# A change to a kernel

A Trainium2 kernel in Tile. Each change is traced through the code before it is run; then its result is given, and at the end why.

## The kernel

This version passes the check below. Parts that the changes do not touch are left out, as marked.

~~~python
from contextlib import ExitStack
import concourse.bass as bass
import concourse.tile as tile
from concourse import mybir
from concourse.masks import make_identity
from concourse._compat import with_exitstack
FP = mybir.dt.float32
BF = mybir.dt.bfloat16
F8 = mybir.dt.float8e4
U8 = mybir.dt.uint8
U32 = mybir.dt.uint32
AF = mybir.ActivationFunctionType
ALU = mybir.AluOpType
AX = mybir.AxisListType
PSUM = bass.MemoryType.PSUM
P = 128
MAGIC = 12582912.0
NEG = -1.0e30
LN_EPS = 1e-5
Q_EPS = 1e-5
@with_exitstack
def flamingo_kernel(
# ... lines 23 to 47 left out
):
    nc = tc.nc
    B, S, D = x.shape
    M = mem.shape[1]
    E = wgT.shape[0]
    F = w1.shape[2]
    NT = S // P
    NK = D // P
    NM = M // P
    NF = F // P
    NH = 16
    HD = D // NH
    CAP = S // E
    HALF = 512
    def pool(stack, name, bufs=1, side=None, space=None):
        kw = {"name": name, "bufs": bufs}
        if side is not None:
            kw["side"] = side
        if space is not None:
            kw["space"] = space
        return stack.enter_context(tc.tile_pool(**kw))
    const = pool(ctx, "const")
    xpool = pool(ctx, "xres")
    ident = const.tile([P, P], FP, tag="ident", name="ident")
    make_identity(nc, ident)
    ident_bf = const.tile([P, P], BF, tag="ident_bf", name="ident_bf")
    nc.vector.tensor_copy(ident_bf, ident)
    ones = const.tile([P, P], FP, tag="ones", name="ones")
    nc.gpsimd.memset(ones, 1.0)
    magic = const.tile([P, 1], FP, tag="magic", name="magic")
    nc.gpsimd.memset(magic, MAGIC)
    iota_e = const.tile([P, E], FP, tag="iota_e", name="iota_e")
    for e in range(E):
        nc.gpsimd.memset(iota_e[:, e : e + 1], float(e))
    xs = []
    for b in range(B):
        xt = xpool.tile([P, NT, D], FP, tag=f"x{b}", name=f"x{b}")
        xs.append(xt)
    gates = const.tile([P, 4], FP, tag="gates", name="gates")
    graw = const.tile([P, 4], FP, tag="graw", name="graw")
# ... lines 88 to 92 left out
    rT = const.tile([P, NK, E], FP, tag="rT", name="rT")
    nc.gpsimd.dma_start(out=rT, in_=routerT.rearrange("(k p) e -> p k e", p=P))
    bq_t = const.tile([P, NK], FP, tag="bq", name="bq_t")
    nc.gpsimd.dma_start(out=bq_t, in_=bq)
    bk_t = const.tile([P, NK], FP, tag="bk", name="bk_t")
    nc.gpsimd.dma_start(out=bk_t, in_=bk)
    bv_t = const.tile([P, D], FP, tag="bv", name="bv_t")
    nc.gpsimd.dma_start(out=bv_t, in_=bv.to_broadcast([P, D]))
    bo_t = const.tile([P, D], FP, tag="bo", name="bo_t")
    nc.gpsimd.dma_start(out=bo_t, in_=bo.to_broadcast([P, D]))
    b1_t = const.tile([P, E, NF], FP, tag="b1", name="b1_t")
    nc.gpsimd.dma_start(out=b1_t, in_=b1)
    stat = pool(ctx, "stat", bufs=3)
    def ln_stats(b, tag):
        mv = stat.tile([P, NT, 2], FP, tag="mv", name=f"mv_{tag}_{b}")
        for j in range(NT):
            bn = stat.tile([P, 6], FP, tag="bn", name=f"bn_{tag}_{b}_{j}")
            nc.vector.bn_stats(bn, xs[b][:, j, :])
            nc.vector.bn_aggr(mv[:, j, :], bn)
        ve = stat.tile([P, NT], FP, tag="ve", name=f"ve_{tag}_{b}")
        nc.vector.tensor_scalar(ve, mv[:, :, 1], LN_EPS, None, ALU.add)
        s0 = stat.tile([P, NT], FP, tag="s0", name=f"s0_{tag}_{b}")
        nc.scalar.activation(s0, ve, AF.Sqrt)
        r0 = stat.tile([P, NT], FP, tag="r0", name=f"r0_{tag}_{b}")
        nc.vector.reciprocal(r0, s0)
        q0 = stat.tile([P, NT], FP, tag="q0", name=f"q0_{tag}_{b}")
        nc.vector.tensor_tensor(q0, ve, r0, ALU.mult)
        s1 = stat.tile([P, NT], FP, tag="s1", name=f"s1_{tag}_{b}")
        nc.vector.tensor_tensor(s1, s0, q0, ALU.add)
        s2 = stat.tile([P, NT], FP, tag="s2", name=f"s2_{tag}_{b}")
        nc.vector.tensor_scalar(s2, s1, 0.5, None, ALU.mult)
        rstd = stat.tile([P, NT], FP, tag=f"rstd{b}", name=f"rstd_{tag}_{b}", bufs=2)
        nc.vector.reciprocal(rstd, s2)
        mean = stat.tile([P, NT], FP, tag=f"mean{b}", name=f"mean_{tag}_{b}", bufs=2)
        nc.vector.tensor_copy(mean, mv[:, :, 0])
        return mean, rstd
    def normalise(dst, b, j, mean, rstd):
        nc.vector.tensor_scalar(
            dst, xs[b][:, j, :], mean[:, j : j + 1], rstd[:, j : j + 1],
            ALU.subtract, ALU.mult,
        )
    def evacuate(i, dst, src):
        if i % 2:
            nc.vector.tensor_copy(dst, src)
        else:
            nc.scalar.copy(dst, src)
    tern_stack = ctx.enter_context(ExitStack())
    ternp = pool(tern_stack, "tern", side="right")
    tern = {}
    wmean = ternp.tile([P, 3, E], FP, tag="wmean", name="wmean")
    def quantise_weight(k, e, rawp, psp):
        src = (wgT, wuT, wdT)[k]
        raw = rawp.tile([P, NK, D], FP, tag="raw", name=f"raw_{k}_{e}")
        nc.gpsimd.dma_start(out=raw, in_=src[e].rearrange("(c p) f -> p c f", p=P))
        rawf = raw.rearrange("p c f -> p (c f)")
        asum = stat.tile([P, 1], FP, tag="asum", name=f"asum_{k}_{e}")
        nc.vector.tensor_reduce(asum, rawf, AX.X, ALU.add, apply_absolute_value=True)
        tot = psp.tile([P, 512], FP, tag="tot", name=f"tot_{k}_{e}")
        nc.tensor.matmul(tot[:, 0:1], lhsT=ones, rhs=asum, start=True, stop=True)
        m = wmean[:, k, e : e + 1]
        nc.vector.tensor_scalar(m, tot[:, 0:1], 1.0 / (D * D), Q_EPS, ALU.mult, ALU.max)
        sw = stat.tile([P, 1], FP, tag="sw", name=f"sw_{k}_{e}")
        nc.vector.reciprocal(sw, m)
        nc.vector.tensor_scalar(rawf, rawf, sw, 1.0, ALU.mult, ALU.min)
        nc.vector.tensor_scalar(rawf, rawf, -1.0, MAGIC, ALU.max, ALU.add)
        t = ternp.tile([P, NK, D], F8, tag=f"t_{k}_{e}", name=f"t_{k}_{e}")
        nc.scalar.activation(
            t.rearrange("p c f -> p (c f)"), rawf, AF.Copy, bias=-MAGIC, saturate=False
        )
        tern[k, e] = t
    with ExitStack() as st:
        rawp = pool(st, "raw", bufs=2)
        memp = pool(st, "mem")
        wk = pool(st, "a_work", bufs=2)
        ps_s = pool(st, "a_ps_s", bufs=2, space=PSUM)
        ps_t = pool(st, "a_ps_t", bufs=2, space=PSUM)
        ps_o = pool(st, "a_ps_o", bufs=1, space=PSUM)
        scale0 = 1.0 / float(D) ** 0.5
        todo = [(k, e) for e in range(E) for k in range(3)]
        per_tile = -(-len(todo) // (B * NT))
        def load_batch(b):
            nc.sync.dma_start(out=xs[b], in_=x[b].rearrange("(t p) d -> p t d", p=P))
            memT_t = memp.tile([P, NK, M], FP, tag="memT", name=f"memT_{b}", bufs=2)
            nc.sync.dma_start(out=memT_t, in_=memT[b].rearrange("(k p) m -> p k m", p=P))
            mem_t = memp.tile([P, NM, D], FP, tag="mem", name=f"mem_{b}")
            nc.sync.dma_start(out=mem_t, in_=mem[b].rearrange("(c p) d -> p c d", p=P))
            mk8 = wk.tile([P, M], U8, tag="mk8", name=f"mk8_{b}")
            nc.sync.dma_start(out=mk8, in_=mask[b : b + 1, :].to_broadcast([P, M]))
            bias = wk.tile([P, M], FP, tag="mbias", name=f"mbias_{b}")
            nc.vector.tensor_scalar(bias, mk8, -1.0, -NEG / scale0, ALU.add, ALU.mult)
            valid = stat.tile([P, 1], FP, tag="valid", name=f"valid_{b}")
            nc.vector.tensor_reduce(valid, mk8, AX.X, ALU.max)
            gv = stat.tile([P, 1], FP, tag="gv", name=f"gv_{b}")
            nc.vector.tensor_tensor(gv, valid, gate_x0, ALU.mult)
            return memT_t, mem_t, bias, gv
        for b in range(B):
            memT_t, mem_t, bias, gv = load_batch(b)
            mean, rstd = ln_stats(b, "a")
            def scores(j):
                xn = wk.tile([P, D], FP, tag="xn", name=f"a_xn_{b}_{j}")
                normalise(xn, b, j, mean, rstd)
                tp = ps_t.tile([P, NK, P], FP, tag="tp", name=f"a_tp_{b}_{j}")
                for k in range(NK):
                    nc.tensor.transpose(tp[:, k, :], xn[:, bass.ts(k, P)], ident)
                xnT = wk.tile([P, NK, P], FP, tag="xnT", name=f"a_xnT_{b}_{j}")
                nc.scalar.copy(xnT, tp)
                s_ps = ps_s.tile([P, M], FP, tag="s", name=f"a_s_{b}_{j}")
                for n in range(M // HALF):
                    for k in range(NK):
                        nc.tensor.matmul(
                            s_ps[:, bass.ts(n, HALF)], lhsT=xnT[:, k, :],
                            rhs=memT_t[:, k, bass.ts(n, HALF)],
                            start=(k == 0), stop=(k == NK - 1),
                        )
                pr = wk.tile([P, M], FP, tag="pr", name=f"a_pr_{b}_{j}")
                mx = stat.tile([P, 1], FP, tag="mx", name=f"a_mx_{b}_{j}")
                nc.vector.tensor_tensor_reduce(
                    out=pr, in0=s_ps, in1=bias, scale=scale0, scalar=-3.0e38,
                    op0=ALU.add, op1=ALU.max, accum_out=mx,
                )
                nmx = stat.tile([P, 1], FP, tag="nmx", name=f"a_nmx_{b}_{j}")
                nc.vector.tensor_scalar(nmx, mx, -1.0, None, ALU.mult)
                rs = stat.tile([P, 1], FP, tag="rs", name=f"a_rs_{b}_{j}")
                nc.scalar.activation(pr, pr, AF.Exp, bias=nmx, accum_out=rs)
                rr = stat.tile([P, 1], FP, tag="rr", name=f"a_rr_{b}_{j}")
                nc.vector.reciprocal(rr, rs)
                co = stat.tile([P, 1], FP, tag="co", name=f"a_co_{b}_{j}")
                nc.vector.tensor_tensor(co, rr, gv, ALU.mult)
                return pr, co
            def readout(j, pr, co):
                prT = wk.tile([P, NM, P], FP, tag="prT", name=f"a_prT_{b}_{j}")
                for h in range(NM // 4):
                    tp = ps_t.tile([P, 4, P], FP, tag="tp", name=f"a_tp2_{b}_{j}_{h}")
                    for c in range(4):
                        nc.tensor.transpose(
                            tp[:, c, :], pr[:, bass.ts(h * 4 + c, P)], ident
                        )
                    evacuate(h, prT[:, bass.ts(h, 4), :], tp)
                o_ps = ps_o.tile([P, D], FP, tag="o", name=f"a_o_{b}_{j}")
                for c in range(NM):
                    nc.tensor.matmul(
                        o_ps, lhsT=prT[:, c, :], rhs=mem_t[:, c, :],
                        start=(c == 0), stop=(c == NM - 1),
                    )
                nc.vector.scalar_tensor_tensor(
                    xs[b][:, j, :], o_ps, co, xs[b][:, j, :], ALU.mult, ALU.add
                )
            pending = None
            for j in range(NT):
                now = (j, *scores(j))
                for _ in range(per_tile):
                    if todo:
                        quantise_weight(*todo.pop(0), rawp, ps_o)
                if pending is not None:
                    readout(*pending)
                pending = now
            readout(*pending)
    w3_stack = ctx.enter_context(ExitStack())
    w3p = pool(w3_stack, "w3")
    proj = []
    for name, w in (("q", WqT), ("k", WkT), ("v", WvT), ("o", WoT)):
        t = w3p.tile([P, NK, D], FP, tag=f"w{name}", name=f"w_{name}")
        nc.sync.dma_start(out=t, in_=w.rearrange("(k p) o -> p k o", p=P))
        proj.append(t)
    wq_t, wk_t, wv_t, wo_t = proj
    with ExitStack() as st:
        wk = pool(st, "b_work", bufs=2)
        ps_t = pool(st, "b_ps_t", bufs=2, space=PSUM)
        ps_1 = pool(st, "b_ps_1", bufs=1, space=PSUM)
        def spread(src, diag, tag, t):
            dst = wk.tile([P, NK, E, P], BF, tag=tag, name=f"{tag}_{t}")
            for i in range(NK):
                tp = ps_t.tile([P, E, P], FP, tag="tp", name=f"tp_{tag}_{t}_{i}")
                for n in range(2):
                    nc.tensor.matmul(
                        tp[:, bass.ts(n, E // 2), :], lhsT=src[:, bass.ts(i, P)],
                        rhs=diag[:, bass.ts(n, E // 2), :], start=True, stop=True,
                    )
                evacuate(i, dst[:, i], tp)
            return dst
        def up(t, mean, rstd):
            b, j = divmod(t, NT)
            xn = wk.tile([P, D], FP, tag="xn", name=f"b_xn_{t}")
            normalise(xn, b, j, mean, rstd)
            tp = ps_t.tile([P, E, P], FP, tag="tp", name=f"b_tp_{t}")
            for k in range(NK):
                nc.tensor.transpose(tp[:, k, :], xn[:, bass.ts(k, P)], ident)
            xnT = wk.tile([P, NK, P], FP, tag="xnT", name=f"b_xnT_{t}")
            nc.scalar.copy(xnT, tp[:, 0:NK, :])
            lg_ps = ps_1.tile([P, 512], FP, tag="lg", name=f"b_lgp_{t}")
            for k in range(NK):
                nc.tensor.matmul(
                    lg_ps[:, 0:E], lhsT=xnT[:, k, :], rhs=rT[:, k, :],
                    start=(k == 0), stop=(k == NK - 1),
                )
            lg = stat.tile([P, E], FP, tag="lg", name=f"b_lg_{t}")
            nc.vector.tensor_copy(lg, lg_ps[:, 0:E])
            m8 = stat.tile([P, 8], FP, tag="m8", name=f"b_m8_{t}")
            nc.vector.max(m8, lg)
            i8 = stat.tile([P, 8], U32, tag="i8", name=f"b_i8_{t}")
            nc.vector.max_index(i8, m8, lg)
            idx = stat.tile([P, 1], FP, tag="idx", name=f"b_idx_{t}")
            nc.vector.tensor_copy(idx, i8[:, 0:1])
            oh = stat.tile([P, E], FP, tag="oh", name=f"b_oh_{t}")
            nc.vector.tensor_scalar(oh, iota_e, idx, None, ALU.is_equal)
            diag = wk.tile([P, E, P], BF, tag="diag", name=f"b_diag_{t}")
            nc.gpsimd.tensor_tensor(
                diag,
                ident_bf.unsqueeze(1).to_broadcast([P, E, P]),
                oh.unsqueeze(2).to_broadcast([P, E, P]),
                ALU.mult,
            )
            ws3 = stat.tile([P, 3, E], FP, tag="ws3", name=f"b_ws3_{t}")
            nc.vector.tensor_tensor(
                ws3, wmean, oh.unsqueeze(1).to_broadcast([P, 3, E]), ALU.mult
            )
            ws = stat.tile([P, 3], FP, tag="ws", name=f"b_ws_{t}")
            nc.vector.tensor_reduce(ws, ws3, AX.X, ALU.add)
            am = stat.tile([P, 1], FP, tag="am", name=f"b_am_{t}")
            nc.vector.tensor_reduce(am, xn, AX.X, ALU.max, apply_absolute_value=True)
            amc = stat.tile([P, 1], FP, tag="amc", name=f"b_amc_{t}")
            nc.vector.tensor_scalar(amc, am, Q_EPS, None, ALU.max)
            ra = stat.tile([P, 1], FP, tag="ra", name=f"b_ra_{t}")
            nc.vector.reciprocal(ra, amc)
            sx = stat.tile([P, 1], FP, tag="sx", name=f"b_sx_{t}")
            nc.vector.tensor_scalar(sx, ra, 127.0, None, ALU.mult)
            xz = wk.tile([P, D], FP, tag="xz", name=f"b_xz_{t}")
            nc.vector.tensor_scalar(xz, xn, sx, MAGIC, ALU.mult, ALU.add)
            xi = wk.tile([P, D], BF, tag="xi", name=f"b_xi_{t}")
            nc.vector.tensor_scalar(xi, xz, -MAGIC, 127.0, ALU.add, ALU.min)
            xm = spread(xi, diag, "xm", t)
            g_ps = ps_1.tile([P, D], FP, tag="g", name=f"b_g_{t}")
            u_ps = ps_1.tile([P, D], FP, tag="u", name=f"b_u_{t}")
            for e in range(E):
                for i in range(NK):
                    first, last = e == 0 and i == 0, e == E - 1 and i == NK - 1
                    nc.tensor.matmul(
                        g_ps, lhsT=xm[:, i, e, :], rhs=tern[0, e][:, i, :],
                        start=first, stop=last,
                    )
                    nc.tensor.matmul(
                        u_ps, lhsT=xm[:, i, e, :], rhs=tern[1, e][:, i, :],
                        start=first, stop=last,
                    )
            r = wk.tile([P, D], FP, tag="r", name=f"b_r_{t}")
            nc.scalar.activation(r, g_ps, AF.Relu)
            h = wk.tile([P, D], FP, tag="h", name=f"b_h_{t}")
            nc.vector.tensor_tensor(h, u_ps, r, ALU.mult)
            nc.vector.tensor_tensor(h, h, r, ALU.mult)
            hm = stat.tile([P, 1], FP, tag="hm", name=f"b_hm_{t}")
            nc.vector.tensor_reduce(hm, h, AX.X, ALU.max, apply_absolute_value=True)
            sc2 = stat.tile([P, 2], FP, tag="sc2", name=f"b_sc2_{t}")
            nc.vector.tensor_scalar(sc2, ws[:, 0:2], amc, 1.0 / 127.0, ALU.mult, ALU.mult)
            c1 = stat.tile([P, 1], FP, tag="c1", name=f"b_c1_{t}")
            nc.vector.tensor_scalar(
                c1, sc2[:, 1:2], sc2[:, 0:1], sc2[:, 0:1], ALU.mult, ALU.mult
            )
            hc = stat.tile([P, 1], FP, tag="hc", name=f"b_hc_{t}")
            nc.vector.tensor_scalar(hc, hm, c1, Q_EPS, ALU.mult, ALU.max)
            rh = stat.tile([P, 1], FP, tag="rh", name=f"b_rh_{t}")
            nc.vector.reciprocal(rh, hc)
            kh = stat.tile([P, 1], FP, tag="kh", name=f"b_kh_{t}")
            nc.vector.tensor_scalar(kh, rh, 127.0, c1, ALU.mult, ALU.mult)
            hz = wk.tile([P, D], FP, tag="hz", name=f"b_hz_{t}")
            nc.scalar.activation(hz, h, AF.Identity, bias=magic, scale=kh)
            hi = wk.tile([P, D], BF, tag="hi", name=f"b_hi_{t}")
            nc.vector.tensor_scalar(hi, hz, -MAGIC, 127.0, ALU.add, ALU.min)
            cd = stat.tile([P, 1], FP, tag="cd", name=f"b_cd_{t}")
            nc.vector.tensor_scalar(cd, hc, 1.0 / 127.0, ws[:, 2:3], ALU.mult, ALU.mult)
            cg = stat.tile([P, 1], FP, tag="cg", name=f"b_cg_{t}")
            nc.vector.tensor_tensor(cg, cd, gate_f0, ALU.mult)
            return hi, diag, cg
        def down(t, hi, diag, cg):
            b, j = divmod(t, NT)
            hm = spread(hi, diag, "hmask", t)
            y_ps = ps_1.tile([P, D], FP, tag="y", name=f"b_y_{t}")
            for e in range(E):
                for i in range(NK):
                    nc.tensor.matmul(
                        y_ps, lhsT=hm[:, i, e, :], rhs=tern[2, e][:, i, :],
                        start=(e == 0 and i == 0), stop=(e == E - 1 and i == NK - 1),
                    )
            nc.vector.scalar_tensor_tensor(
                xs[b][:, j, :], y_ps, cg, xs[b][:, j, :], ALU.mult, ALU.add
            )
        pending = None
        for t in range(B * NT):
            if t % NT == 0:
                mean, rstd = ln_stats(t // NT, "b")
            now = (t, *up(t, mean, rstd))
            if pending is not None:
                down(*pending)
            pending = now
        down(*pending)
    tern_stack.close()
    with ExitStack() as st:
        big = pool(st, "c_big")
        wk = pool(st, "c_work", bufs=2)
        ps_s = ps_t = pool(st, "c_ps_r", bufs=7, space=PSUM)
        ps_o = pool(st, "c_ps_o", bufs=1, space=PSUM)
        scale1 = 1.0 / float(HD) ** 0.5
        ET = mybir.EngineType
        st.enter_context(
            tc.manual_schedule(engines={ET.PE, ET.Activation, ET.DVE, ET.Pool})
        )
        NG = B * NK
        U = 16
        AHEAD = 21
        LAG = 4
        ones_bf = big.tile([P, P], BF, tag="ones_bf", name="c_ones_bf")
        nc.gpsimd.memset(ones_bf, 1.0)
        pieces = []
        for i in range(2):
            t = big.tile([P, NT, 4, HD], BF, tag=f"pc{i}", name=f"c_pc_{i}")
            nc.gpsimd.memset(t, 0.0)
            pieces.append(t)
        memT_of, kT_of, qT_of, v_of, oT_of = {}, {}, {}, {}, {}
        mxn_of, mT_of, e_of, acc_of, ou_of, rec_of = {}, {}, {}, {}, {}, {}
        stats_of, xn_of, xnT_of = {}, {}, {}
        o_bank = ps_o.tile([P, S], FP, tag="o", name="c_o")
        def load_memory(b):
            t = big.tile([P, NK, M], FP, tag="memT", name=f"c_memT_{b}")
            nc.sync.dma_start(out=t, in_=memT[b].rearrange("(k p) m -> p k m", p=P))
            memT_of[b] = t
        def normalise_q(b, j):
            if j == 0:
                xnT_of[b] = [
                    big.tile([P, 2, S], FP, tag="e", name=f"c_xnT_{b}_{i}", bufs=EB)
                    for i in range(2)
                ]
            xn_of[b, j] = wk.tile([P, D], FP, tag="xn", name=f"c_xn_{b}_{j}")
            normalise(xn_of[b, j], b, j, *stats_of[b])
        def turn_q(b, j):
            xn = xn_of.pop((b, j))
            tp = ps_s.tile([P, 4, P], FP, tag="s", name=f"c_tpx_{b}_{j}")
            for k in range(NK):
                nc.tensor.transpose(tp[:, k, :], xn[:, bass.ts(k, P)], ident)
            for i in range(2):
                evacuate(i, xnT_of[b][i][:, :, bass.ts(j, P)], tp[:, 2 * i : 2 * i + 2, :])
        def project_q(b):
            xnT = xnT_of.pop(b)
            for o in range(NK):
                ps = ps_s.tile([P, 512], FP, tag="s", name=f"c_q_{b}_{o}")
# ... lines 436 to 440 left out
                qT = big.tile([P, S], FP, tag="qT", name=f"c_qT_{b}_{o}", bufs=6)
# ... lines 442 to 445 left out
        def project_k(g):
            b, o = divmod(g, NK)
            kT = big.tile([P, M], FP, tag="kT", name=f"c_kT_{g}", bufs=3)
            for n in range(M // HALF):
                ps = ps_s.tile([P, 512], FP, tag="s", name=f"c_k_{g}_{n}")
# ... lines 451 to 460 left out
        def project_v(b):
            for c in range(NM):
                v = big.tile([P, D], FP, tag=f"v{c}", name=f"c_v_{b}_{c}")
                ps = ps_s.tile([P, 512], FP, tag="s", name=f"c_vp_{b}_{c}")
                for k in range(NK):
                    nc.tensor.matmul(
                        ps, lhsT=memT_of[b][:, k, bass.ts(c, P)], rhs=wv_t[:, k, :],
                        start=(k == 0), stop=(k == NK - 1),
                    )
                nc.vector.tensor_tensor(v, ps, bv_t, ALU.add)
                v_of[b, c] = v
        def project_out(b):
            for j in range(NT):
                ps = ps_s.tile([P, 512], FP, tag="s", name=f"c_out_{b}_{j}")
# ... lines 475 to 479 left out
                y = wk.tile([P, D], FP, tag="xn", name=f"c_y_{b}_{j}")
# ... lines 481 to 484 left out
        def score_pairs(t):
# ... lines 486 to 491 left out
            if u < NG * U:
# ... lines 493 to 495 left out
                if ks == 0:
                    mxn_of[gs] = stat.tile(
# ... lines 498 to 501 left out
            for i in todo_s:
                r = slice(i * HD, (i + 1) * HD)
                s_of[i] = ps_s.tile([P, HALF], FP, tag="s", name=f"c_s_{u}_{i}")
# ... lines 505 to 508 left out
            for i in todo_t:
                r = slice(i * HD, i * HD + 3)
                t_of[i] = ps_t.tile([P, S], FP, tag="s", name=f"c_t_{t}_{i}")
# ... lines 512 to 520 left out
            if todo_t:
                e_of[t] = big.tile([P, 2, S], FP, tag="e", name=f"c_e_{t}", bufs=EB)
# ... lines 523 to 528 left out
        def split_maxima(g):
            mxn, pc = mxn_of.pop(g), pieces[g % 2]
            mm = stat.tile([P, NT, 4], FP, tag="cmm", name=f"c_mm_{g}")
            nc.vector.tensor_tensor(mm, mxn[:, 0], mxn[:, 1], ALU.max)
            nm = stat.tile([P, NT, 4], FP, tag="cnm", name=f"c_nm_{g}")
            nc.gpsimd.tensor_scalar(nm, mm, -1.0, None, ALU.mult)
            for i in range(3):
                nc.gpsimd.tensor_copy(pc[:, :, :, i], nm)
                if i < 2:
                    nc.gpsimd.tensor_tensor(nm, nm, pc[:, :, :, i], ALU.subtract)
        def turn_maxima(g):
            tp = ps_s.tile([P, NT, P], BF, tag="s", name=f"c_mtp_{g}")
            for j in range(NT):
                nc.tensor.transpose(
                    tp[:, j, :], pieces[g % 2][:, j].rearrange("p i d -> p (i d)"), ident_bf
                )
            mT = wk.tile([P, S], BF, tag="mT", name=f"c_mT_{g}")
            nc.scalar.copy(mT, tp.rearrange("p j q -> p (j q)"))
            mT_of[g] = mT
        def weigh(g, c, h):
# ... lines 549 to 557 left out
            if c == NM - 1 and h == 1:
                ou_of[g] = wk.tile([P, S], FP, tag="ou", name=f"c_ou_{g}")
                nc.scalar.copy(ou_of[g], o_bank)
        def add_chunks(t):
            g, k = divmod(t, U)
            c, p = divmod(k, 2)
            if c % 4 == 0:
                return
            if c % 4 == 1:
                acc = big.tile([P, 2, S], FP, tag="acc", name=f"c_acc_{t}", bufs=4)
                acc_of[g, c // 4, p] = acc
                nc.gpsimd.tensor_tensor(acc, e_of[t - 2], e_of[t], ALU.add)
            else:
                acc = acc_of[g, c // 4, p]
                nc.gpsimd.tensor_tensor(acc, acc, e_of[t], ALU.add)
        def sum_chunks(g, h):
            ps = ps_s.tile([P, S], FP, tag="s", name=f"c_sum_{g}_{h}")
            for i in range(4):
                nc.tensor.matmul(
                    ps[i * HD : (i + 1) * HD, :], lhsT=ones[:, 0:HD],
                    rhs=acc_of[g, h, i // 2][:, i % 2, :], start=True, stop=True,
                )
            if h == 0:
                rec_of[g] = wk.tile([P, S], FP, tag="rec", name=f"c_rec_{g}", bufs=1)
                nc.scalar.copy(rec_of[g], ps)
            else:
                nc.vector.tensor_tensor(rec_of[g], rec_of[g], ps, ALU.add)
        def divide(g, q):
            rq = rec_of[g][:, bass.ts(q, P)]
            nc.vector.reciprocal(rq, rq)
            if q == NT - 1:
                oT = big.tile([P, S], FP, tag="oT", name=f"c_oT_{g}", bufs=5)
                nc.gpsimd.tensor_tensor(oT, ou_of.pop(g), rec_of[g], ALU.mult)
                oT_of[g] = oT
        EB = 9
        LEAD = AHEAD + 2
# ... lines 594 to 640 left out
    with ExitStack() as st:
        big = pool(st, "d_big")
        wp = pool(st, "d_w", bufs=9)
        wk = pool(st, "d_work", bufs=2)
        ps_t = pool(st, "d_ps_t", bufs=2, space=PSUM)
        ps_h = pool(st, "d_ps_h", bufs=3, space=PSUM)
        ps_o = pool(st, "d_ps_o", bufs=2, space=PSUM)
        NW = 4
        FW = F // NW
        xnT = big.tile([P, NK, B, S], FP, tag="xnT", name="d_xnT")
        for b in range(B):
            mean, rstd = ln_stats(b, "d")
            for j in range(NT):
                xn = wk.tile([P, D], FP, tag="xn", name=f"d_xn_{b}_{j}")
                normalise(xn, b, j, mean, rstd)
                tp = ps_t.tile([P, NK, P], FP, tag="tp", name=f"d_tp_{b}_{j}")
# ... lines 657 to 659 left out
        for e in range(E):
            w1c, w2c = [], []
            for n in range(NW):
                t = wp.tile([P, NK, FW], FP, tag="w", name=f"d_w1_{e}_{n}")
# ... lines 664 to 667 left out
            for n in range(NW):
                t = wp.tile([P, NF // NW, D], FP, tag="w", name=f"d_w2_{e}_{n}")
# ... lines 670 to 673 left out
            b2_t = wk.tile([P, D], FP, tag="b2", name=f"d_b2_{e}")
            nc.gpsimd.dma_start(out=b2_t, in_=b2[e : e + 1, :].to_broadcast([P, D]))
            hT = wk.tile([P, NF, B * CAP], FP, tag="hT", name=f"d_hT_{e}")
            for f in range(NF):
                ps = ps_h.tile([P, 512], FP, tag="h", name=f"d_h_{e}_{f}")
# ... lines 679 to 691 left out
            for half in range(B * CAP // P):
                ps = ps_o.tile([P, D], FP, tag="o", name=f"d_o_{e}_{half}")
# ... lines 694 to 709 left out
def kernel(**inputs):
# ... lines 711 to 714 left out
    E, _, F = a["L1_ffn_w1"].shape
# ... lines 716 to 741 left out
    args = [
        nc.dram_tensor(k, v.shape, mybir.dt.from_np(v.dtype), kind="ExternalInput").ap()
        for k, v in arrays.items()
    ]
    args.append(nc.dram_tensor("out_0", a["x"].shape, FP, kind="ExternalOutput").ap())
# ... lines 747 to 751 left out
~~~

## The check

Each version is built for the chip and then run in the instruction-level simulator with its race detector on. The run must end, and the outputs must be finite and agree with the reference within bounds. A version can fail by a data race, a semaphore race, a deadlock, NaN or inf, wrong values, a read of memory that it has not written, or a refusal by the build. The simulator fills memory that was never written with NaN and refuses most reads of bytes that still belong to an earlier tile. Tile gives a tile its slot at its first write; tiles of one tag take their slots in the order in which the code first writes them, while other ready work may be reordered; a deadlock over slots is found when the kernel is built.

## Change 1, to the kernel above

~~~diff
--- before.py
+++ after.py
@@ -136,10 +136,20 @@
             nc.vector.tensor_copy(dst, src)
         else:
             nc.scalar.copy(dst, src)
-    tern_stack = ctx.enter_context(ExitStack())
-    ternp = pool(tern_stack, "tern", side="right")
-    tern = {}
-    wmean = ternp.tile([P, 3, E], FP, tag="wmean", name="wmean")
+    NQ = B * NT
+    NS = NQ + E - 1
+    RW = D + 2
+    sort_stack = ctx.enter_context(ExitStack())
+    sortp = pool(sort_stack, "sort", side="right")
+    tern_d = tc.dram_tile([E * P, 3 * NK * D], U8, name="tern_d")
+    rows_d = tc.dram_tile([NS * P, RW], BF, name="rows_d")
+    y_d = tc.dram_tile([NS * P, D], FP, name="y_d")
+    wmean = sortp.tile([P, 3, E], FP, tag="wmean", name="wmean")
+    idx_all = sortp.tile([P, NQ], FP, tag="idx_all", name="idx_all")
+    pos = sortp.tile([P, NQ], U32, tag="pos", name="pos")
+    widx = sortp.tile([P, NS], U32, tag="widx", name="widx")
+    ws_all = sortp.tile([P, NS, 3], FP, tag="ws_all", name="ws_all")
+    rows = [sortp.tile([P, RW], BF, tag=f"row{t}", name=f"row_{t}") for t in range(NQ)]
     def quantise_weight(k, e, rawp, psp):
         src = (wgT, wuT, wdT)[k]
         raw = rawp.tile([P, NK, D], FP, tag="raw", name=f"raw_{k}_{e}")
@@ -155,11 +165,54 @@
         nc.vector.reciprocal(sw, m)
         nc.vector.tensor_scalar(rawf, rawf, sw, 1.0, ALU.mult, ALU.min)
         nc.vector.tensor_scalar(rawf, rawf, -1.0, MAGIC, ALU.max, ALU.add)
-        t = ternp.tile([P, NK, D], F8, tag=f"t_{k}_{e}", name=f"t_{k}_{e}")
-        nc.scalar.activation(
-            t.rearrange("p c f -> p (c f)"), rawf, AF.Copy, bias=-MAGIC, saturate=False
+        t = rawp.tile([P, NK * D], F8, tag="tern", name=f"t_{k}_{e}")
+        nc.scalar.activation(t, rawf, AF.Copy, bias=-MAGIC, saturate=False)
+        nc.scalar.dma_start(
+            out=tern_d[bass.ts(e, P), bass.ts(k, NK * D)], in_=t.bitcast(U8)
         )
-        tern[k, e] = t
+    def route(b, wk, ps_t, ps_o):
+        mean, rstd = ln_stats(b, "b")
+        am = stat.tile([P, NT], FP, tag="am", name=f"b_am_{b}")
+        xns = []
+        for j in range(NT):
+            t = b * NT + j
+            xn = wk.tile([P, D], FP, tag=f"bxn{j}", name=f"b_xn_{t}", bufs=1)
+            xns.append(xn)
+            normalise(xn, b, j, mean, rstd)
+            nc.vector.tensor_reduce(
+                am[:, j : j + 1], xn, AX.X, ALU.max, apply_absolute_value=True
+            )
+            tp = ps_t.tile([P, NK, P], FP, tag="tp", name=f"b_tp_{t}")
+            for k in range(NK):
+                nc.tensor.transpose(tp[:, k, :], xn[:, bass.ts(k, P)], ident)
+            xnT = wk.tile([P, NK, P], FP, tag="xnT", name=f"b_xnT_{t}")
+            nc.scalar.copy(xnT, tp)
+            lg_ps = ps_o.tile([P, 512], FP, tag="tot", name=f"b_lgp_{t}")
+            for k in range(NK):
+                nc.tensor.matmul(
+                    lg_ps[:, 0:E], lhsT=xnT[:, k, :], rhs=rT[:, k, :],
+                    start=(k == 0), stop=(k == NK - 1),
+                )
+            lg = stat.tile([P, E], FP, tag="lg", name=f"b_lg_{t}")
+            nc.vector.tensor_copy(lg, lg_ps[:, 0:E])
+            m8 = stat.tile([P, 8], FP, tag="m8", name=f"b_m8_{t}")
+            nc.vector.max(m8, lg)
+            i8 = stat.tile([P, 8], U32, tag="i8", name=f"b_i8_{t}")
+            nc.vector.max_index(i8, m8, lg)
+            nc.vector.tensor_copy(idx_all[:, t : t + 1], i8[:, 0:1])
+        amc = stat.tile([P, NT], FP, tag="amc", name=f"b_amc_{b}")
+        nc.vector.tensor_scalar(amc, am, Q_EPS, None, ALU.max)
+        ra = stat.tile([P, NT], FP, tag="ra", name=f"b_ra_{b}")
+        nc.vector.reciprocal(ra, amc)
+        sx = stat.tile([P, NT], FP, tag="sx", name=f"b_sx_{b}")
+        nc.vector.tensor_scalar(sx, ra, 127.0, None, ALU.mult)
+        for j in range(NT):
+            t = b * NT + j
+            nc.vector.tensor_scalar(
+                xns[j], xns[j], sx[:, j : j + 1], MAGIC, ALU.mult, ALU.add
+            )
+            nc.vector.tensor_scalar(rows[t][:, 0:D], xns[j], -MAGIC, 127.0, ALU.add, ALU.min)
+            nc.gpsimd.tensor_copy(rows[t][:, D:RW].bitcast(FP), amc[:, j : j + 1])
     with ExitStack() as st:
         rawp = pool(st, "raw", bufs=2)
         memp = pool(st, "mem")
@@ -247,6 +300,7 @@
                     readout(*pending)
                 pending = now
             readout(*pending)
+            route(b, wk, ps_t, ps_o)
     w3_stack = ctx.enter_context(ExitStack())
     w3p = pool(w3_stack, "w3")
     proj = []
@@ -257,134 +311,190 @@
     wq_t, wk_t, wv_t, wo_t = proj
     with ExitStack() as st:
         wk = pool(st, "b_work", bufs=2)
+        wt_p = pool(st, "b_wt", bufs=3)
+        with ExitStack() as st2:
+            ps_1 = pool(st2, "b_ps_1", bufs=1, space=PSUM)
+            zero = wk.tile([P, RW], BF, tag="zero", name="b_zero", bufs=1)
+            nc.gpsimd.memset(zero, 0.0)
+            for i in range(NS):
+                nc.sync.dma_start(out=rows_d[bass.ts(i, P), :], in_=zero)
+            earlier = wk.tile([P, P], BF, tag="earlier", name="b_earlier", bufs=1)
+            nc.gpsimd.memset(earlier, 1.0)
+            nc.gpsimd.affine_select(
+                out=earlier, in_=earlier, compare_op=ALU.is_gt, fill=0.0, base=0,
+                pattern=[[1, P]], channel_multiplier=-1,
+            )
+            ones_b = wk.tile([P, P], BF, tag="ones_b", name="b_ones", bufs=1)
+            nc.gpsimd.memset(ones_b, 1.0)
+            lane = wk.tile([P, 1], FP, tag="lane", name="b_lane", bufs=1)
+            nc.gpsimd.iota(
+                lane, pattern=[[0, 1]], base=0, channel_multiplier=1,
+                allow_small_or_imprecise_dtypes=True,
+            )
+            first = wk.tile([P, NS], FP, tag="first", name="b_first", bufs=1)
+            nc.gpsimd.iota(
+                first, pattern=[[P, NS]], base=0, channel_multiplier=0,
+                allow_small_or_imprecise_dtypes=True,
+            )
+            oh = wk.tile([P, NQ, E], BF, tag="oh", name="b_oh", bufs=1)
+            nc.vector.tensor_tensor(
+                oh, iota_e.unsqueeze(1).to_broadcast([P, NQ, E]),
+                idx_all.unsqueeze(2).to_broadcast([P, NQ, E]), ALU.is_equal,
+            )
+            cnt_ps = ps_1.tile([P, NQ, E], FP, tag="cnt", name="b_cntp")
+            nc.tensor.matmul(cnt_ps, lhsT=ones_b, rhs=oh, start=True, stop=True)
+            rank_ps = ps_1.tile([P, NQ, E], FP, tag="rank", name="b_rankp")
+            nc.tensor.matmul(rank_ps, lhsT=earlier, rhs=oh, start=True, stop=False)
+            for t in range(NQ - 1):
+                n = NQ - 1 - t
+                nc.tensor.matmul(
+                    rank_ps[:, t + 1 : NQ, :], lhsT=ones_b,
+                    rhs=oh[:, t : t + 1, :].to_broadcast([P, n, E]),
+                    start=False, stop=(n == 1),
+                )
+            cnt = stat.tile([P, E], FP, tag="cnt", name="b_cnt", bufs=1)
+            nc.vector.tensor_reduce(
+                cnt, cnt_ps.rearrange("p t e -> p e t"), AX.X, ALU.add
+            )
+            n1 = stat.tile([P, E], FP, tag="n1", name="b_n1", bufs=1)
+            nc.vector.tensor_scalar(
+                n1, cnt, 1.0 / P, (P - 1.0) / P - 0.5 + 0.5 / P, ALU.mult, ALU.add
+            )
+            n2 = stat.tile([P, E], FP, tag="n2", name="b_n2", bufs=1)
+            nc.vector.tensor_scalar(n2, n1, MAGIC, None, ALU.add)
+            room = stat.tile([P, E], FP, tag="room", name="b_room", bufs=1)
+            nc.vector.tensor_scalar(room, n2, -MAGIC, float(P), ALU.add, ALU.mult)
+            ends = stat.tile([P, E], FP, tag="ends", name="b_ends", bufs=1)
+            nc.vector.tensor_copy(ends[:, 0:1], room[:, 0:1])
+            for e in range(1, E):
+                nc.vector.tensor_tensor(
+                    ends[:, e : e + 1], ends[:, e - 1 : e], room[:, e : e + 1], ALU.add
+                )
+            off = stat.tile([P, E], FP, tag="off", name="b_off", bufs=1)
+            nc.vector.tensor_tensor(off, ends, room, ALU.subtract)
+            place = wk.tile([P, NQ, E], FP, tag="place", name="b_place", bufs=1)
+            nc.vector.tensor_tensor(
+                place, rank_ps, off.unsqueeze(1).to_broadcast([P, NQ, E]), ALU.add
+            )
+            nc.vector.tensor_tensor(place, place, oh, ALU.mult)
+            posf = stat.tile([P, NQ], FP, tag="posf", name="b_posf", bufs=1)
+            nc.vector.tensor_reduce(posf, place, AX.X, ALU.add)
+            nc.vector.tensor_copy(pos, posf)
+            for t in range(NQ):
+                nc.gpsimd.indirect_dma_start(
+                    out=rows_d[:, :],
+                    out_offset=bass.IndirectOffsetOnAxis(ap=pos[:, t : t + 1], axis=0),
+                    in_=rows[t][:, :], in_offset=None,
+                )
+            over = wk.tile([P, NS, E - 1], FP, tag="over", name="b_over", bufs=1)
+            nc.vector.tensor_tensor(
+                over, first.unsqueeze(2).to_broadcast([P, NS, E - 1]),
+                ends[:, 0 : E - 1].unsqueeze(1).to_broadcast([P, NS, E - 1]), ALU.is_ge,
+            )
+            expert = stat.tile([P, NS], FP, tag="expert", name="b_expert", bufs=1)
+            nc.vector.tensor_reduce(expert, over, AX.X, ALU.add)
+            widf = stat.tile([P, NS], FP, tag="widf", name="b_widf", bufs=1)
+            nc.vector.tensor_scalar(widf, expert, float(P), lane, ALU.mult, ALU.add)
+            nc.vector.tensor_copy(widx, widf)
+            ohs = wk.tile([P, NS, E], FP, tag="ohs", name="b_ohs", bufs=1)
+            nc.vector.tensor_tensor(
+                ohs, iota_e.unsqueeze(1).to_broadcast([P, NS, E]),
+                expert.unsqueeze(2).to_broadcast([P, NS, E]), ALU.is_equal,
+            )
+            for k in range(3):
+                wsk = wk.tile([P, NS, E], FP, tag="wsk", name=f"b_wsk_{k}", bufs=1)
+                nc.vector.tensor_tensor(
+                    wsk, ohs, wmean[:, k].unsqueeze(1).to_broadcast([P, NS, E]), ALU.mult
+                )
+                nc.vector.tensor_reduce(ws_all[:, :, k], wsk, AX.X, ALU.add)
         ps_t = pool(st, "b_ps_t", bufs=2, space=PSUM)
-        ps_1 = pool(st, "b_ps_1", bufs=1, space=PSUM)
-        def spread(src, diag, tag, t):
-            dst = wk.tile([P, NK, E, P], BF, tag=tag, name=f"{tag}_{t}")
-            for i in range(NK):
-                tp = ps_t.tile([P, E, P], FP, tag="tp", name=f"tp_{tag}_{t}_{i}")
-                for n in range(2):
-                    nc.tensor.matmul(
-                        tp[:, bass.ts(n, E // 2), :], lhsT=src[:, bass.ts(i, P)],
-                        rhs=diag[:, bass.ts(n, E // 2), :], start=True, stop=True,
-                    )
-                evacuate(i, dst[:, i], tp)
+        ps_g = pool(st, "b_ps_g", bufs=2, space=PSUM)
+        def turn(src, tag, i):
+            tp = ps_t.tile([P, NK, P], BF, tag="tp", name=f"b_tp_{tag}_{i}")
+            for k in range(NK):
+                nc.tensor.transpose(tp[:, k, :], src[:, bass.ts(k, P)], ident_bf)
+            dst = wk.tile([P, NK, P], BF, tag=tag, name=f"b_{tag}_{i}")
+            nc.scalar.copy(dst, tp)
             return dst
-        def up(t, mean, rstd):
-            b, j = divmod(t, NT)
-            xn = wk.tile([P, D], FP, tag="xn", name=f"b_xn_{t}")
-            normalise(xn, b, j, mean, rstd)
-            tp = ps_t.tile([P, E, P], FP, tag="tp", name=f"b_tp_{t}")
+        def up(i):
+            row = wk.tile([P, RW], BF, tag="row", name=f"b_row_{i}", bufs=3)
+            nc.sync.dma_start(out=row, in_=rows_d[bass.ts(i, P), :])
+            wt = wt_p.tile([P, 3 * NK * D], U8, tag="wt", name=f"b_wt_{i}")
+            nc.gpsimd.indirect_dma_start(
+                out=wt[:, :], out_offset=None, in_=tern_d[:, :],
+                in_offset=bass.IndirectOffsetOnAxis(ap=widx[:, i : i + 1], axis=0),
+            )
+            w = wt.bitcast(F8).rearrange("p (k c f) -> p k c f", k=3, c=NK)
+            amc = row[:, D:RW].bitcast(FP)
+            ws = ws_all[:, i, :]
+            xT = turn(row, "xT", i)
+            g_ps = ps_g.tile([P, D], FP, tag="g", name=f"b_g_{i}")
+            u_ps = ps_g.tile([P, D], FP, tag="u", name=f"b_u_{i}")
             for k in range(NK):
-                nc.tensor.transpose(tp[:, k, :], xn[:, bass.ts(k, P)], ident)
-            xnT = wk.tile([P, NK, P], FP, tag="xnT", name=f"b_xnT_{t}")
-            nc.scalar.copy(xnT, tp[:, 0:NK, :])
-            lg_ps = ps_1.tile([P, 512], FP, tag="lg", name=f"b_lgp_{t}")
+                nc.tensor.matmul(
+                    g_ps, lhsT=xT[:, k, :], rhs=w[:, 0, k, :],
+                    start=(k == 0), stop=(k == NK - 1),
+                )
             for k in range(NK):
                 nc.tensor.matmul(
-                    lg_ps[:, 0:E], lhsT=xnT[:, k, :], rhs=rT[:, k, :],
+                    u_ps, lhsT=xT[:, k, :], rhs=w[:, 1, k, :],
                     start=(k == 0), stop=(k == NK - 1),
                 )
-            lg = stat.tile([P, E], FP, tag="lg", name=f"b_lg_{t}")
-            nc.vector.tensor_copy(lg, lg_ps[:, 0:E])
-            m8 = stat.tile([P, 8], FP, tag="m8", name=f"b_m8_{t}")
-            nc.vector.max(m8, lg)
-            i8 = stat.tile([P, 8], U32, tag="i8", name=f"b_i8_{t}")
-            nc.vector.max_index(i8, m8, lg)
-            idx = stat.tile([P, 1], FP, tag="idx", name=f"b_idx_{t}")
-            nc.vector.tensor_copy(idx, i8[:, 0:1])
-            oh = stat.tile([P, E], FP, tag="oh", name=f"b_oh_{t}")
-            nc.vector.tensor_scalar(oh, iota_e, idx, None, ALU.is_equal)
-            diag = wk.tile([P, E, P], BF, tag="diag", name=f"b_diag_{t}")
-            nc.gpsimd.tensor_tensor(
-                diag,
-                ident_bf.unsqueeze(1).to_broadcast([P, E, P]),
-                oh.unsqueeze(2).to_broadcast([P, E, P]),
-                ALU.mult,
-            )
-            ws3 = stat.tile([P, 3, E], FP, tag="ws3", name=f"b_ws3_{t}")
-            nc.vector.tensor_tensor(
-                ws3, wmean, oh.unsqueeze(1).to_broadcast([P, 3, E]), ALU.mult
-            )
-            ws = stat.tile([P, 3], FP, tag="ws", name=f"b_ws_{t}")
-            nc.vector.tensor_reduce(ws, ws3, AX.X, ALU.add)
-            am = stat.tile([P, 1], FP, tag="am", name=f"b_am_{t}")
-            nc.vector.tensor_reduce(am, xn, AX.X, ALU.max, apply_absolute_value=True)
-            amc = stat.tile([P, 1], FP, tag="amc", name=f"b_amc_{t}")
-            nc.vector.tensor_scalar(amc, am, Q_EPS, None, ALU.max)
-            ra = stat.tile([P, 1], FP, tag="ra", name=f"b_ra_{t}")
-            nc.vector.reciprocal(ra, amc)
-            sx = stat.tile([P, 1], FP, tag="sx", name=f"b_sx_{t}")
-            nc.vector.tensor_scalar(sx, ra, 127.0, None, ALU.mult)
-            xz = wk.tile([P, D], FP, tag="xz", name=f"b_xz_{t}")
-            nc.vector.tensor_scalar(xz, xn, sx, MAGIC, ALU.mult, ALU.add)
-            xi = wk.tile([P, D], BF, tag="xi", name=f"b_xi_{t}")
-            nc.vector.tensor_scalar(xi, xz, -MAGIC, 127.0, ALU.add, ALU.min)
-            xm = spread(xi, diag, "xm", t)
-            g_ps = ps_1.tile([P, D], FP, tag="g", name=f"b_g_{t}")
-            u_ps = ps_1.tile([P, D], FP, tag="u", name=f"b_u_{t}")
-            for e in range(E):
-                for i in range(NK):
-                    first, last = e == 0 and i == 0, e == E - 1 and i == NK - 1
-                    nc.tensor.matmul(
-                        g_ps, lhsT=xm[:, i, e, :], rhs=tern[0, e][:, i, :],
-                        start=first, stop=last,
-                    )
-                    nc.tensor.matmul(
-                        u_ps, lhsT=xm[:, i, e, :], rhs=tern[1, e][:, i, :],
-                        start=first, stop=last,
-                    )
-            r = wk.tile([P, D], FP, tag="r", name=f"b_r_{t}")
+            r = wk.tile([P, D], FP, tag="r", name=f"b_r_{i}")
             nc.scalar.activation(r, g_ps, AF.Relu)
-            h = wk.tile([P, D], FP, tag="h", name=f"b_h_{t}")
+            h = wk.tile([P, D], FP, tag="h", name=f"b_h_{i}")
             nc.vector.tensor_tensor(h, u_ps, r, ALU.mult)
             nc.vector.tensor_tensor(h, h, r, ALU.mult)
-            hm = stat.tile([P, 1], FP, tag="hm", name=f"b_hm_{t}")
+            hm = stat.tile([P, 1], FP, tag="hm", name=f"b_hm_{i}")
             nc.vector.tensor_reduce(hm, h, AX.X, ALU.max, apply_absolute_value=True)
-            sc2 = stat.tile([P, 2], FP, tag="sc2", name=f"b_sc2_{t}")
+            sc2 = stat.tile([P, 2], FP, tag="sc2", name=f"b_sc2_{i}")
             nc.vector.tensor_scalar(sc2, ws[:, 0:2], amc, 1.0 / 127.0, ALU.mult, ALU.mult)
-            c1 = stat.tile([P, 1], FP, tag="c1", name=f"b_c1_{t}")
+            c1 = stat.tile([P, 1], FP, tag="c1", name=f"b_c1_{i}")
             nc.vector.tensor_scalar(
                 c1, sc2[:, 1:2], sc2[:, 0:1], sc2[:, 0:1], ALU.mult, ALU.mult
             )
-            hc = stat.tile([P, 1], FP, tag="hc", name=f"b_hc_{t}")
+            hc = stat.tile([P, 1], FP, tag="hc", name=f"b_hc_{i}")
             nc.vector.tensor_scalar(hc, hm, c1, Q_EPS, ALU.mult, ALU.max)
-            rh = stat.tile([P, 1], FP, tag="rh", name=f"b_rh_{t}")
+            rh = stat.tile([P, 1], FP, tag="rh", name=f"b_rh_{i}")
             nc.vector.reciprocal(rh, hc)
-            kh = stat.tile([P, 1], FP, tag="kh", name=f"b_kh_{t}")
+            kh = stat.tile([P, 1], FP, tag="kh", name=f"b_kh_{i}")
             nc.vector.tensor_scalar(kh, rh, 127.0, c1, ALU.mult, ALU.mult)
-            hz = wk.tile([P, D], FP, tag="hz", name=f"b_hz_{t}")
+            hz = wk.tile([P, D], FP, tag="hz", name=f"b_hz_{i}")
             nc.scalar.activation(hz, h, AF.Identity, bias=magic, scale=kh)
-            hi = wk.tile([P, D], BF, tag="hi", name=f"b_hi_{t}")
+            hi = wk.tile([P, D], BF, tag="hi", name=f"b_hi_{i}")
             nc.vector.tensor_scalar(hi, hz, -MAGIC, 127.0, ALU.add, ALU.min)
-            cd = stat.tile([P, 1], FP, tag="cd", name=f"b_cd_{t}")
+            cd = stat.tile([P, 1], FP, tag="cd", name=f"b_cd_{i}")
             nc.vector.tensor_scalar(cd, hc, 1.0 / 127.0, ws[:, 2:3], ALU.mult, ALU.mult)
-            cg = stat.tile([P, 1], FP, tag="cg", name=f"b_cg_{t}")
+            cg = stat.tile([P, 1], FP, tag="cg", name=f"b_cg_{i}")
             nc.vector.tensor_tensor(cg, cd, gate_f0, ALU.mult)
-            return hi, diag, cg
-        def down(t, hi, diag, cg):
-            b, j = divmod(t, NT)
-            hm = spread(hi, diag, "hmask", t)
-            y_ps = ps_1.tile([P, D], FP, tag="y", name=f"b_y_{t}")
-            for e in range(E):
-                for i in range(NK):
-                    nc.tensor.matmul(
-                        y_ps, lhsT=hm[:, i, e, :], rhs=tern[2, e][:, i, :],
-                        start=(e == 0 and i == 0), stop=(e == E - 1 and i == NK - 1),
-                    )
-            nc.vector.scalar_tensor_tensor(
-                xs[b][:, j, :], y_ps, cg, xs[b][:, j, :], ALU.mult, ALU.add
-            )
+            return w, hi, cg
+        def down(i, w, hi, cg):
+            hT = turn(hi, "hT", i)
+            y_ps = ps_g.tile([P, D], FP, tag="y", name=f"b_y_{i}")
+            for k in range(NK):
+                nc.tensor.matmul(
+                    y_ps, lhsT=hT[:, k, :], rhs=w[:, 2, k, :],
+                    start=(k == 0), stop=(k == NK - 1),
+                )
+            y = wk.tile([P, D], FP, tag="y", name=f"b_ys_{i}")
+            nc.vector.tensor_scalar(y, y_ps, cg, None, ALU.mult)
+            nc.sync.dma_start(out=y_d[bass.ts(i, P), :], in_=y)
         pending = None
-        for t in range(B * NT):
-            if t % NT == 0:
-                mean, rstd = ln_stats(t // NT, "b")
-            now = (t, *up(t, mean, rstd))
+        for i in range(NS):
+            now = (i, *up(i))
             if pending is not None:
                 down(*pending)
             pending = now
         down(*pending)
-    tern_stack.close()
+        for t in range(NQ):
+            b, j = divmod(t, NT)
+            back = wk.tile([P, D], FP, tag="back", name=f"b_back_{t}", bufs=4)
+            nc.gpsimd.indirect_dma_start(
+                out=back[:, :], out_offset=None, in_=y_d[:, :],
+                in_offset=bass.IndirectOffsetOnAxis(ap=pos[:, t : t + 1], axis=0),
+            )
+            nc.vector.tensor_tensor(xs[b][:, j, :], xs[b][:, j, :], back, ALU.add)
+    sort_stack.close()
     with ExitStack() as st:
         big = pool(st, "c_big")
         wk = pool(st, "c_work", bufs=2)
~~~

### Trace

**Step 1. Hunks in order.**
- Hunk 1: the `tern` pool goes. `sort` (side right) arrives with `wmean`, `idx_all`, `pos`, `widx`, `ws_all` and `rows`, plus DRAM tiles `tern_d`, `rows_d`, `y_d`.
- Hunk 2: ternary weights go into `rawp` tag `tern`, then by DMA to `tern_d`. `route` is new, using tags `bxn{j}`, `xnT`, `tp`, `tot`.
- Hunk 3: `route(b, wk, ps_t, ps_o)` follows each batch's last `readout`.
- Hunk 4: the one-hot phase becomes a sort. It zeroes `rows_d`, counts, ranks, scatters, computes `widx` and `ws_all`, runs NS slots of `up`/`down`, and gathers back.
- Hunk 4 ends with `sort_stack.close()`.

**Step 2. Sizes.** `nc.vector.max` over `lg` fits E = 8, and `o_bank` [P, S] in one bank fits S = 512. D = 512 gives NK = 4, and S = 512 gives NT = 4. The old phase then held `tp` 2×2 banks plus `lg`, `g`, `u`, `y`: 8, consistent. B is not printed as a number; B = 4 is used by hand, so NQ = 16, NS = 23, RW = 514.

**Step 3. PSUM.** `route` uses `tp` [P,4,128] fp32, the 2 KiB that `scores` already gives the tag, and `tot` [P,512] fp32, already in `a_ps_o`. No new bank arises. In the sort, `cnt` and `rank` are 128 fp32 = 512 bytes, one bank each, and their pool closes with `st2`. Afterwards `tp` takes 2 banks and `g`, `u`, `y` take 2 each: 8 of 8.

**Step 4. SBUF.** The right side loses 24×2 KiB = 48 KiB. It gains 16 rows of 1028 bytes plus under 1 KiB. Phase a adds `bxn0..3` (8 KiB) and `tern` (4 KiB), so it shrinks. Phase b loses `xm`, `hmask` (16 KiB each) and `diag`, and gains `wt` at 3×6 KiB, `back` 8 KiB, `y` 4 KiB and `row` 3 KiB. `stat` loses `oh`, `ws3`, `ws`, `idx` and gains nine small single-buffer tags, about even.

**Step 5. Are all of `tern_d`'s bytes written?** `todo` holds 24 pairs and `per_tile` is ceil(24/16) = 2, so it empties at tile 12. Each write covers rows e·128 to e·128+127 and columns k·2048 to k·2048+2047. The last, (2,7), ends at row 1023, column 6143. The gather reads `tern_d[:, :]`, so its tracked read covers every writer. The copy into `t` and the DMA out of it are ordered by Tile.

**Step 6. `route`.** It reads `xs[b]` after `readout(*pending)` wrote the last tile. `am` gets columns 0 to 3 before `amc` reads it. `bxn{j}` with one slot is next written in the following batch, after the final read into `rows[t]`; no cycle. `rows[t]` columns 0:512 come from VectorE and 512:514 from GpSimd through a `FP` bitcast: byte 1024 is a multiple of 4, and 514 bf16 is 257 fp32. The Trainium skill ("SBUF — State Buffer") asks only for an element-aligned start. All 514 columns are written.

**Step 7. Rank.** `affine_select` keeps 1 where i − p > 0, so `earlier[p, i]` is 1 for p < i. With it as `lhsT`, output row m sums tokens k < m: the strict rank. The first matmul has `start=True` over all 128 columns. The t loop adds tile 0's counts to tiles 1..15 (n = 15), tile 7's to 8..15 (n = 8), tile 14's to 15 (n = 1, stop). Can a partial range overwrite? The Trainium skill ("PSUM — Partial Sum Buffer") says a matmul without `first_mm` adds where the bit is set; the first matmul set them all. `cnt_ps` is another bank, so its start cannot clear these.

**Step 8. Ceiling.** The addend is 127/128 − 0.5 + 1/256 = 0.49609375. Count 0 rounds to 0; count 1 gives 0.5039, so 1; 128 gives 1.496, so 1; 129 gives 1.504, so 2. `ends` is a prefix sum and `off` is its start. The sum of ceilings is at most floor((2048 + 8·127)/128) = 23 = NS. So `pos` stays below 2944, and it is distinct per token. The skill's DMA warning about repeated scatter indices ("DMA: Bandwidth & Descriptors") is met.

**Step 9. Slots.** `expert` counts `ends[0..6]` at or below i·128. It lies in 0..7 and is equal on all partitions, because `cnt` came through all-ones. An unused tail slot gets 7. `widx` = expert·128 + lane, at most 1023, in bounds. Partition p receives weight row p of that expert, in order (k c f), as written. `ws_all` is filled for k = 0, 1, 2 before `up` reads it.

**Step 10. DRAM order.** Zeros cover `rows_d` blocks 0 to 22. The scatters name `rows_d[:, :]`, so each overlaps the zeroes and comes after them. Loads of block i overlap the scatters and come after. `y_d` is written for all 23 blocks before the gathers on `y_d[:, :]`. This rests on Tile tracking a `tc.dram_tile` like other tiles.

**Step 11. Padding rows.** Zeros give `amc` = 0, `c1` = 0, `hc` = 1e-5, `rh` = 1e5, `kh` = 0, `h` = 0: finite, and y = 0. No token gathers them.

**Step 12. Does NaN arise from the packed fp32?** `rows[t]` moves as bf16, and the low half of `amc` can look like a bf16 NaN or inf (about 1 token in 256). Arithmetic reads it only through `.bitcast(FP)`, and `turn` reads only `bass.ts(k, P)`, columns 0 to 511. The same-dtype DMAs do not cast the bits. A finiteness test on a DMA's bf16 view would trip here; nothing printed decides that. It stays an open risk.

**Step 13. Pipeline.** At trip i, `up(i)` holds `wt` i while `down(i-1)` reads `wt` i−1: two of 3 slots. `hi` has two live of 2, `cg` two of 3. Trip 0 has no pending and trip 22 ends with the closing `down`. `tp` is freed by `nc.scalar.copy`. bf16 transposes write bf16 into [P,4,128], unit step with even runs. Matmuls take bf16 and F8 operands as before, out to fp32. Integers to 127 are exact in bf16.

**Step 14. Result path.** `back` for tile t uses the same `pos` as the scatter, so every token gets its own row times `cg`. Phases c and d read `xs` afterwards; `tern` has no later reader in the printed lines. Some lines of kernel, project_k, project_out, project_q, score_pairs and weigh are not printed.

**Step 15. Weighing.** No certain fault was found. The riskiest access is the scatter into `rows_d` followed by block loads; `out=rows_d[:, :]` closes its order and the 23-block bound closes its range. The main doubt is the fp32 value carried as bf16 through DMA, which would fail as NaN on the way. The forecast is a pass.

Verdict before the run: it passes the check (chance of passing: 66 in 100).

### Result

The version produced NaN or inf.

~~~text
NonfiniteError: row_1_119 has 1 nan elements, 0.0015199416342412452%
~~~

## Trying a fix

Step 12 found it: `row_1` is `rows[1]`, and 1 of its 128·514 = 65792 bf16 elements is the printed 0.00152 percent. `RW = D + 2` set this off. Storing rows as fp32 words keeps the bits, and every word stays finite, packed bf16 integers included.

~~~diff
--- before.py
+++ after.py
@@ -139,9 +139,9 @@
     NQ = B * NT
     NS = NQ + E - 1
-    RW = D + 2
+    RW = D // 2 + 1
     sort_stack = ctx.enter_context(ExitStack())
     sortp = pool(sort_stack, "sort", side="right")
     tern_d = tc.dram_tile([E * P, 3 * NK * D], U8, name="tern_d")
-    rows_d = tc.dram_tile([NS * P, RW], BF, name="rows_d")
+    rows_d = tc.dram_tile([NS * P, RW], FP, name="rows_d")
     y_d = tc.dram_tile([NS * P, D], FP, name="y_d")
     wmean = sortp.tile([P, 3, E], FP, tag="wmean", name="wmean")
@@ -150,5 +150,5 @@
     widx = sortp.tile([P, NS], U32, tag="widx", name="widx")
     ws_all = sortp.tile([P, NS, 3], FP, tag="ws_all", name="ws_all")
-    rows = [sortp.tile([P, RW], BF, tag=f"row{t}", name=f"row_{t}") for t in range(NQ)]
+    rows = [sortp.tile([P, RW], FP, tag=f"row{t}", name=f"row_{t}") for t in range(NQ)]
     def quantise_weight(k, e, rawp, psp):
         src = (wgT, wuT, wdT)[k]
@@ -212,6 +212,8 @@
                 xns[j], xns[j], sx[:, j : j + 1], MAGIC, ALU.mult, ALU.add
             )
-            nc.vector.tensor_scalar(rows[t][:, 0:D], xns[j], -MAGIC, 127.0, ALU.add, ALU.min)
-            nc.gpsimd.tensor_copy(rows[t][:, D:RW].bitcast(FP), amc[:, j : j + 1])
+            nc.vector.tensor_scalar(
+                rows[t][:, 0 : D // 2].bitcast(BF), xns[j], -MAGIC, 127.0, ALU.add, ALU.min
+            )
+            nc.gpsimd.tensor_copy(rows[t][:, D // 2 : RW], amc[:, j : j + 1])
     with ExitStack() as st:
         rawp = pool(st, "raw", bufs=2)
@@ -315,5 +317,5 @@
         with ExitStack() as st2:
             ps_1 = pool(st2, "b_ps_1", bufs=1, space=PSUM)
-            zero = wk.tile([P, RW], BF, tag="zero", name="b_zero", bufs=1)
+            zero = wk.tile([P, RW], FP, tag="zero", name="b_zero", bufs=1)
             nc.gpsimd.memset(zero, 0.0)
             for i in range(NS):
@@ -418,5 +420,5 @@
             return dst
         def up(i):
-            row = wk.tile([P, RW], BF, tag="row", name=f"b_row_{i}", bufs=3)
+            row = wk.tile([P, RW], FP, tag="row", name=f"b_row_{i}", bufs=3)
             nc.sync.dma_start(out=row, in_=rows_d[bass.ts(i, P), :])
             wt = wt_p.tile([P, 3 * NK * D], U8, tag="wt", name=f"b_wt_{i}")
@@ -426,7 +428,7 @@
             )
             w = wt.bitcast(F8).rearrange("p (k c f) -> p k c f", k=3, c=NK)
-            amc = row[:, D:RW].bitcast(FP)
+            amc = row[:, D // 2 : RW]
             ws = ws_all[:, i, :]
-            xT = turn(row, "xT", i)
+            xT = turn(row[:, 0 : D // 2].bitcast(BF), "xT", i)
             g_ps = ps_g.tile([P, D], FP, tag="g", name=f"b_g_{i}")
             u_ps = ps_g.tile([P, D], FP, tag="u", name=f"b_u_{i}")
~~~

Each word of a row is now either the fp32 `amc` or two bf16 integers, whose upper one gives a finite exponent, so scatter and reload see no NaN. A row remains 1028 bytes, so no space total moves. New is the narrowing bitcast of a sliced fp32 tile. The gathers and the block loads come after the failing scatter and may hide a second fault; a pass is still the likelier end. Chance of passing: 82 in 100.

The patched version passed the check.

The run confirms that rows declared fp32 pass; the patched version was not run on a chip. The patch only quiets the check: each row's 1028 bytes and all orderings stay as they were, and nothing is given up. No single hunk was tested alone. The forecast's "the failing scatter" is a likely reading, not a shown one: the message names `row_1` and no instruction.

## Why change 1 failed

The deciding rule is that the data a DMA moves is tested for NaN in the dtype of the view it is read through, even where its bits are only carried; the scatter reads `rows[t][:, :]` with no bitcast, so that dtype is the declared bf16. The message's percentage shows that the elements were counted as bf16. That carrying alone is tested follows from the printed code, where no arithmetic reads those two columns as bf16, and from the pass of the same bytes declared fp32. Before the change no printed line carried an fp32 value in a bf16 tile. By the Trainium skill ("DMA: Bandwidth & Descriptors") an ordinary DMA is a memcpy, and one from bf16 to bf16, as here, does not cast. Arithmetic reads the carried value only as fp32, so by the printed code only the checker objects.

The trace in hindsight. Step 12 found the place and the mechanism, then closed it with "nothing printed decides that. It stays an open risk", and step 15 forecast a pass over it. The assumption left unchecked was that a same-dtype DMA of carried bits escapes the finiteness test. The check's own outcome list names NaN or inf apart from wrong values, and `rows` was declared `BF` and is read by the scatter with no bitcast, so a test of that read would take it as bf16. Step 12 also stopped at a rate. With its "about 1 token in 256" and the 16 × 128 = 2048 tokens of the hand case B = 4, about 8 tokens would carry a NaN or inf pattern, so under such a test failure was nearly certain on random input.

Step 4 left out phase b's added `wk` tiles (`zero`, `oh`, `place`, `ohs`, `xT`, `hT` and others). They are small beside the removed `xm` and `hmask`, so its conclusion stands. The 23 slots and the rounding addend 0.49609375 recount correctly. The patched version passed, so the run showed no second fault.

To carry over. When a change packs fp32 values into a tile declared bf16, multiply the share of half-words that look like NaN or inf by the number of values carried, and expect this simulator to test them in the dtype of the view that reads them, which is bf16 where the read takes no bitcast, even if only a DMA moves them. A tile declared in a dtype in which every carried word is finite, with bitcast views for the other parts, carries the same bytes and passes that test.
